# Merging the PE completion semaphores of the expert loop, with the vector engine's output step moved one trip later

A Trainium2 kernel in raw Bass, reviewed for correctness before it was run.

## The reference

~~~python
import numpy as np
import jax
import jax.numpy as jnp
def _softmax(x, axis=-1):
    return jax.nn.softmax(x, axis=axis)
def _gelu(x):
    return jax.nn.gelu(x, approximate=True)
def _silu(x):
    return jax.nn.silu(x)
def _sigmoid(x):
    return jax.nn.sigmoid(x)
def _layernorm(x, axis=-1, eps=1e-05):
    m = jnp.mean(x, axis=axis, keepdims=True)
    v = jnp.var(x, axis=axis, keepdims=True)
    return (x - m) / jnp.sqrt(v + eps)
def _scatter_add(tgt, idx, src, axis=0):
    return tgt.at[idx].add(src)
def _segment_sum(src, seg, n):
    return jax.ops.segment_sum(src, seg, n)
kernel_name = 'mk_macaron_d1_jaxref_r8_a8f6b9'
def setup_inputs(seed: int=0):
    np.random.seed(seed)
    _w = jnp.asarray
    def _L0_attn_setup():
        import jax, jax.numpy as jnp
        import numpy as np
        B, L = (2, 512)
        D_MODEL, D_INNER, D_STATE, D_CONV, DT_RANK = (128, 256, 16, 4, 64)
        EPS = 1e-05
        key = jax.random.key(seed)
        ks = jax.random.split(key, 8)
        s = lambda k, shape, scale=0.02: jax.random.normal(k, shape, jnp.float32) * scale
        A_init = jnp.tile(jnp.arange(1, D_STATE + 1, dtype=jnp.float32), (D_INNER, 1))
        return {'x': jax.random.normal(ks[0], (B, L, D_MODEL), jnp.float32), 'W_in': s(ks[1], (D_MODEL, 2 * D_INNER)), 'conv_w': s(ks[2], (D_INNER, D_CONV), 0.2), 'conv_b': jnp.zeros((D_INNER,), jnp.float32), 'W_x': s(ks[3], (D_INNER, DT_RANK + 2 * D_STATE)), 'W_dt': s(ks[4], (DT_RANK, D_INNER), 0.1), 'b_dt': jnp.full((D_INNER,), -4.6, jnp.float32), 'A_log': jnp.log(A_init), 'D_skip': jnp.ones((D_INNER,), jnp.float32), 'W_out': s(ks[5], (D_INNER, D_MODEL)), 'ln_g': jnp.ones((D_MODEL,), jnp.float32), 'ln_b': jnp.zeros((D_MODEL,), jnp.float32)}
    _L0_attn_in = _L0_attn_setup()
    def _L0_ffn_setup():
        import jax, jax.numpy as jnp
        import numpy as np
        B, S, DIM, FFN, E = (4, 256, 128, 512, 8)
        key = jax.random.key(seed)
        k0, k1, k2, k3 = jax.random.split(key, 4)
        scale = 0.02
        return {'hidden_states': jax.random.normal(k0, (B, S, DIM), jnp.float32), 'router_w': jax.random.normal(k1, (DIM, E), jnp.float32) * scale, 'router_b': jnp.zeros((E,), jnp.float32), 'w1': jax.random.normal(k2, (E, DIM, 2 * FFN), jnp.float32) * scale, 'w2': jax.random.normal(k3, (E, FFN, DIM), jnp.float32) * scale}
    _L0_ffn_in = _L0_ffn_setup()
    _d = {'L0_attn_x': _L0_attn_in['x'], 'L0_attn_W_in': _L0_attn_in['W_in'], 'L0_attn_conv_w': _L0_attn_in['conv_w'], 'L0_attn_conv_b': _L0_attn_in['conv_b'], 'L0_attn_W_x': _L0_attn_in['W_x'], 'L0_attn_W_dt': _L0_attn_in['W_dt'], 'L0_attn_b_dt': _L0_attn_in['b_dt'], 'L0_attn_A_log': _L0_attn_in['A_log'], 'L0_attn_D_skip': _L0_attn_in['D_skip'], 'L0_attn_W_out': _L0_attn_in['W_out'], 'L0_attn_ln_g': _L0_attn_in['ln_g'], 'L0_attn_ln_b': _L0_attn_in['ln_b'], 'L0_ffn_router_w': _L0_ffn_in['router_w'], 'L0_ffn_router_b': _L0_ffn_in['router_b'], 'L0_ffn_w1': _L0_ffn_in['w1'], 'L0_ffn_w2': _L0_ffn_in['w2']}
    _x0 = _d['L0_attn_x']
    _d['L0_attn_x'] = jax.random.normal(jax.random.fold_in(jax.random.key(seed), 1), (2, 1024, 128), dtype=_x0.dtype)
    del _x0
    return _d
def reference(L0_attn_x, L0_attn_W_in, L0_attn_conv_w, L0_attn_conv_b, L0_attn_W_x, L0_attn_W_dt, L0_attn_b_dt, L0_attn_A_log, L0_attn_D_skip, L0_attn_W_out, L0_attn_ln_g, L0_attn_ln_b, L0_ffn_router_w, L0_ffn_router_b, L0_ffn_w1, L0_ffn_w2):
    def _L0_attn_ref(x, W_in, conv_w, conv_b, W_x, W_dt, b_dt, A_log, D_skip, W_out, ln_g, ln_b):
        import jax, jax.numpy as jnp
        import numpy as np
        B, L = (2, 512)
        D_MODEL, D_INNER, D_STATE, D_CONV, DT_RANK = (128, 256, 16, 4, 64)
        EPS = 1e-05
        Bsz, Lseq, _ = x.shape
        xz = x @ W_in
        xc, z = jnp.split(xz, 2, axis=-1)
        xp = jnp.pad(xc, ((0, 0), (D_CONV - 1, 0), (0, 0)))
        xc = sum((xp[:, k:k + Lseq, :] * conv_w[:, k] for k in range(D_CONV))) + conv_b
        xc = jax.nn.silu(xc)
        dbl = xc @ W_x
        dt_r = dbl[..., :DT_RANK]
        Bm = dbl[..., DT_RANK:DT_RANK + D_STATE]
        Cm = dbl[..., DT_RANK + D_STATE:]
        dt = jax.nn.softplus(dt_r @ W_dt + b_dt)
        A = -jnp.exp(A_log)
        def step(h, inps):
            x_t, dt_t, B_t, C_t = inps
            dA = jnp.exp(dt_t[..., None] * A)
            h = dA * h + (dt_t * x_t)[..., None] * B_t[:, None, :]
            y_t = jnp.einsum('bds,bs->bd', h, C_t)
            return (h, y_t)
        h0 = jnp.zeros((Bsz, D_INNER, D_STATE), x.dtype)
        xs = (xc.transpose(1, 0, 2), dt.transpose(1, 0, 2), Bm.transpose(1, 0, 2), Cm.transpose(1, 0, 2))
        _, ys = jax.lax.scan(step, h0, xs)
        y = ys.transpose(1, 0, 2) + xc * D_skip
        y = y * jax.nn.silu(z)
        out = y @ W_out
        mu = out.mean(-1, keepdims=True)
        var = out.var(-1, keepdims=True)
        return (out - mu) / jnp.sqrt(var + EPS) * ln_g + ln_b
    def _L0_ffn_ref(hidden_states, router_w, router_b, w1, w2):
        import jax, jax.numpy as jnp
        import numpy as np
        B, S, DIM, FFN, E = (4, 256, 128, 512, 8)
        b, s, d = hidden_states.shape
        x = hidden_states.reshape(-1, d)
        logits = x @ router_w + router_b
        route = jax.nn.softmax(logits, axis=1)
        max_prob = jnp.max(route, axis=1, keepdims=True)
        max_ind = jnp.argmax(route, axis=1)
        out = jnp.zeros_like(x)
        num_experts = w1.shape[0]
        for e in range(num_experts):
            h = x @ w1[e]
            a, g = jnp.split(h, 2, axis=1)
            y = jax.nn.silu(a) * g @ w2[e]
            out = jnp.where((max_ind == e)[:, None], y, out)
        out = out * max_prob
        return out.reshape(b, s, d)
    x = L0_attn_x
    x = x + 0.5 * _L0_ffn_ref(_layernorm(x, axis=-1), L0_ffn_router_w, L0_ffn_router_b, L0_ffn_w1, L0_ffn_w2)
    x = x + _L0_attn_ref(_layernorm(x, axis=-1), L0_attn_W_in, L0_attn_conv_w, L0_attn_conv_b, L0_attn_W_x, L0_attn_W_dt, L0_attn_b_dt, L0_attn_A_log, L0_attn_D_skip, L0_attn_W_out, L0_attn_ln_g, L0_attn_ln_b)
    x = x + 0.5 * _L0_ffn_ref(_layernorm(x, axis=-1), L0_ffn_router_w, L0_ffn_router_b, L0_ffn_w1, L0_ffn_w2)
    return x
_drawn_inputs = setup_inputs
def setup_inputs(seed=0):
    import zlib
    import numpy as np
    out = dict(_drawn_inputs(seed))
    spreads = {'L0_attn_conv_b': (0.0, 0.1),
     'L0_attn_b_dt': (-4.599999904632568, 0.6),
     'L0_attn_D_skip': (1.0, 0.2),
     'L0_attn_ln_g': (1.0, 0.2),
     'L0_attn_ln_b': (0.0, 0.1),
     'L0_ffn_router_b': (0.0, 0.8)}
    factors = {'L0_attn_W_x': 8.0,
     'L0_attn_W_dt': 8.0,
     'L0_attn_A_log': 8.0,
     'L0_ffn_router_w': 8.0,
     'L0_ffn_w1': 8.0,
     'L0_ffn_w2': 8.0}
    for name, (base, spread) in spreads.items():
        noise = np.random.default_rng([zlib.crc32(name.encode()), seed]).standard_normal(out[name].shape)
        drawn = base * np.exp(spread * noise) if base else spread * noise
        out[name] = jnp.asarray(drawn.astype(out[name].dtype))
    for name, factor in factors.items():
        out[name] = (out[name] * factor).astype(out[name].dtype)
    return out
~~~

## The kernel before

This version passed the check below.

Parts that the change does not touch are left out, as marked.

~~~python
from contextlib import ExitStack
import concourse.bass as bass
from concourse import mybir
ALU = mybir.AluOpType
ACT = mybir.ActivationFunctionType
AX = mybir.AxisListType
F32 = mybir.dt.float32
BF16 = mybir.dt.bfloat16
I32 = mybir.dt.int32
U32 = mybir.dt.uint32
P = 128
EPS = 1e-5
GROUP = 4
def macaron_kernel(nc, x_in, W_in, conv_w, conv_b, W_x, W_dt, b_dt, A_log, D_skip, W_out, ln_g, ln_b,
                   router_w, router_b, w1, w2, out):
    B, L, D = x_in.shape
    N = B * L
    NT = N // P
    NG = NT // GROUP
    E = router_w.shape[1]
    F = w2.shape[1]
    FC = F // P
    DI = W_out.shape[0]
    NH = DI // P
    S = A_log.shape[1]
    TAPS = conv_w.shape[1]
    R = W_dt.shape[0]
    BC = R + 2 * S
    CH = 512
    NC = N // CH
    CPB = L // CH
    SLOT_TILES = (N + E * (P - 1)) // P
    PAD = TAPS - 1
    LOG_P = P.bit_length() - 1
    M_LOADS = 9 + 2 * NH
    RW = D + 4
    PROB, RSTD, SHIFT = D, D + 1, D + 2
    XS_RING, AHEAD, YS_RING = 10, 8, 4
    W1_RING, NORM_RING, TURN_RING, U_RING = 3, 4, 3, 3
    LAG = 2
    EARLY_EXPERTS = 5
    LATE_BEHIND = (2, 5, 8)
    FULL = N // P
    BIG = float(1 << 30)
    ds = bass.ds
    assert D == P and NH == 2 and E == 8 and 2 * S == 32 and SLOT_TILES % 2 == 1
    with ExitStack() as ctx:
        def sb(name, shape, dt=F32):
            return ctx.enter_context(nc.sbuf_tensor(name, shape, dt))
        def sem(name):
            return ctx.enter_context(nc.semaphore(name))
        token_rows = nc.dram_tensor("token_rows", (N, RW), F32).ap()
        c_rows = nc.dram_tensor("c_rows", (S, N), F32).ap()
        x_rows = nc.dram_tensor("x_rows", (N, D), F32).ap()
        B_diag = nc.dram_tensor("B_diag", (B, S, 2, P * P), F32).ap()
        ident = sb("ident", [P, P])
        centre = sb("centre", [P, P])
        earlier = sb("earlier", [P, P], BF16)
# ... lines 59 to 131 left out
        H_RING, DECAY_RING, SCALED_RING = 4, 4, 2
        C_RING, HC_RING = 3, 3
        TB = L // P
        ACT_TILES, DIAG_TILES, DIAG_RING = TB - 2, 2, 4
        assert (C_RING + HC_RING + CPB) * L == E * 2 * F and CPB == B == NH == 2
        phase = sb("phase", [P, NH * B * (PAD + L) + 16 * CH])
        def carve(*shapes):
# ... lines 139 to 150 left out
            return views
        xs_sb, xsn_sb, xsT_sb, w1_tile, gate_sb, u_sb, ys_sb, lanes, tiles1, tiles2 = carve(
            (P, XS_RING, RW), (P, NORM_RING, D), (P, TURN_RING, P), (P, W1_RING, 2 * F), (P, 2, F), (P, U_RING, F),
            (P, YS_RING, D),
            (P, NT * P // 2), (P, NT * SLOT_TILES // 2), (P, NT * 2 * SLOT_TILES // 2))
# ... lines 156 to 175 left out
        psum = ctx.enter_context(nc.psum_tensor("psum", [P, 8, 512], F32))
        loaded_x = [sem(f"loaded_x{g}") for g in range(NG)]
        loaded_small = sem("loaded_small")
        loaded_w = [sem("loaded_w_early"), sem("loaded_w_rest")]
        experts_landed = sem("experts_landed")
        loaded_m = sem("loaded_m")
        ident_ready = sem("ident_ready")
        centre_ready = sem("centre_ready")
        consts_ready = sem("consts_ready")
        pool_step = sem("pool_step")
        dve_step = sem("dve_step")
        pool_count, dve_count = [0], [0]
        def norm_sems(tag):
            return {n: sem(f"{tag}_{n}") for n in (
                "var_ready", "std_ready", "shift_ready", "xn_even", "xn_odd")}
        def ffn_sems(tag, n):
            xs_before = [16 * n * len(range(k, SLOT_TILES, XS_RING)) for k in range(XS_RING)]
            f = {n: sem(f"{tag}_{n}") for n in (
                "var_ready", "std_ready", "shift_ready", "xT_psum", "xT_ready", "logits_psum", "sub_ready",
                "expo_ready", "chosen_ready", "prefix_psum", "at_tile_ready", "at_lane_ready", "info_psum",
                "row_ready", "row_stored", "token_row_ready", "tile_expert_ready", "xsn_ready",
                "xsT_psum", "xsT_ready", "w1_ready", "h_a", "h_g", "gate_ready", "u_ready", "ys_psum",
                "ys_ready")}
            f["xs_loaded"], f["xs_before"] = xs_loaded, xs_before
            f["ys_stored"] = ys_stored
            f["ys_before"] = [16 * n * len(range(k, SLOT_TILES, YS_RING)) for k in range(YS_RING)]
            return f
        xs_loaded = [sem(f"xs_loaded{k}") for k in range(XS_RING)]
        ys_stored = [sem(f"ys_stored{k}") for k in range(YS_RING)]
        x_back = [sem(f"x_back{g}") for g in range(NG)]
        FF = [ffn_sems("ffn0", 0), ffn_sems("ffn1", 1)]
        FF[0].update({n: sem(f"ffn0_{n}") for n in ("router_psum", "router_ready")})
        M = {n: sem(f"m_{n}") for n in (
            "A_exp", "neg_A_ready", "pads_clear", "xc_psum", "z_psum", "xc_pre_ready", "silu_z_ready",
            "conv_step", "xc_ready", "proj_psum", "dtxT_dve", "hC_last", "v_psum", "soft_abs_ready", "soft_exp_ready",
            "soft_ln_ready", "round_ready", "dve_err_ready", "dve_log_ready", "dt_ready",
            "dtx_ready", "lifted", "bc_ready", "x_plus_b", "dtxT_psum", "dtxT_ready", "B_cols_psum", "B_cols_ready",
            "scaled_ready", "dBx_psum", "dA_ready", "scan_done", "hC_ready", "summed", "yz_ready", "yzT_psum", "yzT_ready", "o_psum",
            "w1_again", "W_centred", "o_squared", "o_std_ready", "o_scaled", "x_ready")}
        M["zeros_ready"], M["diag_clear"] = sem("m_zeros_ready"), sem("m_diag_clear")
        M["diag_stored"] = [sem(f"m_diag_stored{b}") for b in range(B)]
        M["diag_loaded"] = [sem(f"m_diag_loaded{r}") for r in range(DIAG_RING)]
        M["c_stored"] = [sem(f"m_c_stored{b}") for b in range(B)]
        M["C_loaded"] = [sem(f"m_C_loaded{r}") for r in range(C_RING)]
# ... lines 220 to 222 left out
        def norm_variance(dve, s, src, arrives, tiles):
            for j in range(tiles.start, tiles.stop):
                if arrives and j % GROUP == 0:
                    signal, count = arrives[j // GROUP]
                    dve.wait_ge(signal, count)
                last = nc.vector.bn_stats(stats[:, j, :], src(j))
            norm_spread(dve, s, last, tiles)
        def norm_spread(dve, s, last, tiles):
            chain(dve, last)
            mean_even, mean_odd, diff = stats[:, tiles, 1], stats[:, tiles, 4], mean_diff[:, tiles]
            nc.vector.tensor_tensor(mean_sum[:, tiles], mean_even, mean_odd, ALU.add)
# ... lines 234 to 253 left out
        ALL = slice(0, NT)
# ... lines 255 to 271 left out
        def keep_warm(count, bank):
            for _ in range(count):
                nc.tensor.matmul(psum[:, bank, 0:P], ident[:], ident[:], start=True, stop=True)
        def pool_chain(pool, instruction):
            pool_count[0] += 1
            instruction.then_inc(pool_step, 1)
            pool.wait_ge(pool_step, pool_count[0])
        by_token = "(j p) d -> p j d"
        def wait_scattered(sp, f):
            for k in range(YS_RING):
                sp.wait_ge(f["ys_stored"][k], f["ys_before"][k] + 16 * ((SLOT_TILES - 1 - k) // YS_RING + 1))
        def store_rows(sp, f):
            sp.wait_ge(f["row_ready"], 1)
            for g in range(0, NG, 2):
                store_group(nc.sync, f, g)
        def store_group(engine, f, g):
            engine.dma_start(token_rows[g * CH:(g + 1) * CH, :].rearrange(by_token, p=P),
                             x_tok[:, g * GROUP:(g + 1) * GROUP, :]).then_inc(f["row_stored"], 16)
        def ys_bank(t):
            return psum[:, 6 - t % 2, 0:D]
        def xsT_bank(t):
            return psum[:, 7 - 3 * (t % 2), 0:P]
        def ffn_gpsimd(pool, f, into):
            def gather(t):
                if t == FULL:
                    pool.wait_ge(f["token_row_ready"], 2)
                if t >= XS_RING:
                    pool.wait_ge(f["ys_ready"], t - XS_RING + 1)
                nc.gpsimd.indirect_dma_start(xs_sb[:, t % XS_RING, :], None, token_rows,
                                             bass.IndirectOffsetOnAxis(ap=token_row[:, t:t + 1], axis=0)
                                             ).then_inc(f["xs_loaded"][t % XS_RING], 16)
            def scatter(t):
                pool.wait_ge(f["ys_ready"], t + 1)
                nc.gpsimd.indirect_dma_start(into, bass.IndirectOffsetOnAxis(ap=token_row[:, t:t + 1], axis=0),
                                             ys_sb[:, t % YS_RING, :], None).then_inc(f["ys_stored"][t % YS_RING], 16)
            pool.wait_ge(f["row_stored"], 16 * NG)
            pool.wait_ge(f["token_row_ready"], 1)
            for t in range(AHEAD):
                gather(t)
            for t in range(SLOT_TILES):
                if t + AHEAD < SLOT_TILES:
                    gather(t + AHEAD)
                scatter(t)
        def ffn_vector(dve, f, arrives):
# ... lines 316 to 380 left out
            nc.vector.tensor_reduce(own_row[:], own.rearrange("p a t -> p t a"), AX.X, ALU.add)
            chain(dve, nc.vector.tensor_reduce(head_row[:], head.rearrange("p a t -> p t a"), AX.X, ALU.add))
            chain(dve, nc.vector.scalar_tensor_tensor(out=lent_row[:], in0=own_row[:], scalar=0.0, in1=head_row[:],
                                                      op0=ALU.is_equal, op1=ALU.mult))
            nc.vector.tensor_tensor(token_row[:, first], own_row[:, first], lent_row[:, first], ALU.add
                                    ).then_inc(f["token_row_ready"], 1)
            nc.vector.tensor_tensor(all_row[:], own_row[:], lent_row[:], ALU.add)
            nc.vector.tensor_copy(tile_expert[:, first], tile_expert_f[:, first])
            nc.vector.tensor_scalar(beyond[:], tile_expert_f[:, rest], float(E), None, ALU.is_equal)
            chain(dve, nc.vector.tensor_scalar(stand_in[:], tile_expert_f[:, again], -float(E), None, ALU.add))
            nc.vector.tensor_tensor(again_row[:], all_row[:, again], beyond[:], ALU.mult)
            chain(dve, nc.vector.tensor_tensor(stand_in[:], stand_in[:], beyond[:], ALU.mult))
            nc.vector.tensor_tensor(token_row[:, rest], all_row[:, rest], again_row[:], ALU.add
                                    ).then_inc(f["token_row_ready"], 1)
            nc.vector.tensor_tensor(tile_expert[:, rest], tile_expert_f[:, rest], stand_in[:], ALU.add
                                    ).then_inc(f["tile_expert_ready"], 1)
            def pick(t):
                e = nc.vector.value_load(tile_expert[0:1, t:t + 1], min_val=0, max_val=E - 1)
                if arrives:
                    dve.wait_ge(experts_landed, e + 1)
                if t >= W1_RING:
                    dve.wait_ge(f["h_g"], t - W1_RING + 1)
                nc.vector.tensor_copy(w1_tile[:, t % W1_RING, :], w1_sb[:, ds(e * (2 * F), 2 * F)]).then_inc(f["w1_ready"], 1)
            def gate(t):
                k = t % 2
                dve.wait_ge(f["gate_ready"], t + 1)
                dve.wait_ge(f["h_g"], t + 1)
                if t >= U_RING:
                    dve.wait_ge(f["ys_psum"], t - U_RING + 1)
                nc.vector.tensor_tensor(u_sb[:, t % U_RING, :], gate_sb[:, k, :], psum[:, 2 * k + 1, :],
                                        ALU.mult).then_inc(f["u_ready"], 1)
            def give(t):
                dve.wait_ge(f["ys_psum"], t + 1)
                dve.wait_ge(f["xs_loaded"][t % XS_RING], f["xs_before"][t % XS_RING] + 16 * (t // XS_RING + 1))
                if t >= YS_RING:
                    dve.wait_ge(f["ys_stored"][t % YS_RING], f["ys_before"][t % YS_RING] + 16 * (t // YS_RING))
                nc.vector.scalar_tensor_tensor(out=ys_sb[:, t % YS_RING, :], in0=ys_bank(t),
                                               scalar=xs_sb[:, t % XS_RING, PROB:PROB + 1],
                                               in1=xs_sb[:, t % XS_RING, 0:D], op0=ALU.mult, op1=ALU.add
                                               ).then_inc(f["ys_ready"], 1)
            dve.wait_ge(f["tile_expert_ready"], 1)
            if not arrives:
                dve.wait_ge(M["w1_again"], 16 * E)
            for t in range(W1_RING - 1):
                pick(t)
            for t in range(SLOT_TILES - 1):
                if t + W1_RING - 1 < SLOT_TILES:
                    pick(t + W1_RING - 1)
                gate(t)
                if t >= LAG:
                    give(t - LAG)
            give(SLOT_TILES - 3)
            gate(SLOT_TILES - 1)
            give(SLOT_TILES - 2)
            give(SLOT_TILES - 1)
        def ffn_scalar(act, f, centred):
            if centred:
                nc.scalar.preload_act_table(ACT.Sqrt)
                act.wait_ge(f["router_psum"], 1)
                nc.scalar.copy(router_c[:], psum[:, 5, 0:E]).then_inc(f["router_ready"], 1)
            for g in range(NG):
                act.wait_ge(f["xT_psum"], g + 1)
                nc.scalar.copy(xnT[:, g * CH:(g + 1) * CH], psum[:, g, :]).then_inc(f["xT_ready"], 1)
            if centred:
                act.wait_ge(consts_ready, 1)
            deviation(act, f)
            nc.scalar.preload_act_table(ACT.Exp)
            act.wait_ge(f["sub_ready"], 1)
            nc.scalar.activation(expo[:], logits[:], ACT.Exp).then_inc(f["expo_ready"], 1)
            nc.scalar.preload_act_table(ACT.Silu)
            act.wait_ge(f["row_ready"], 1)
            for g in range(1, NG, 2):
                store_group(nc.scalar, f, g)
            def norm(t):
                act.wait_ge(f["xs_loaded"][t % XS_RING], f["xs_before"][t % XS_RING] + 16 * (t // XS_RING + 1))
                if t >= NORM_RING:
                    act.wait_ge(f["xsT_psum"], t - NORM_RING + 1)
                xs = xs_sb[:, t % XS_RING, :]
                nc.scalar.activation(xsn_sb[:, t % NORM_RING, :], xs[:, 0:D], ACT.Identity, bias=xs[:, SHIFT:SHIFT + 1],
                                     scale=xs[:, RSTD:RSTD + 1]).then_inc(f["xsn_ready"], 1)
            def turn(t):
                act.wait_ge(f["xsT_psum"], t + 1)
                if t >= TURN_RING:
                    act.wait_ge(f["h_g"], t - TURN_RING + 1)
                nc.scalar.copy(xsT_sb[:, t % TURN_RING, :], xsT_bank(t)).then_inc(f["xsT_ready"], 1)
            def silu(t):
                act.wait_ge(f["h_a"], t + 1)
                if t >= 2:
                    act.wait_ge(f["u_ready"], t - 1)
                nc.scalar.activation(gate_sb[:, t % 2, :], psum[:, 2 * (t % 2), :], ACT.Silu).then_inc(f["gate_ready"], 1)
            norm(0)
            turn(0)
            norm(1)
            turn(1)
            norm(2)
            norm(3)
            for t in range(SLOT_TILES):
                silu(t)
                if t + 2 < SLOT_TILES:
                    turn(t + 2)
                if t + NORM_RING < SLOT_TILES:
                    norm(t + NORM_RING)
        def ffn_tensor(pe, f, arrives):
            if arrives:
                pe.wait_ge(loaded_small, 32)
                pe.wait_ge(centre_ready, 1)
                nc.tensor.matmul(psum[:, 5, 0:E], centre[:], router_sb[:], start=True, stop=True
                                 ).then_inc(f["router_psum"], 1)
            def turn_x(g):
                if arrives:
                    pe.wait_ge(arrives[g], 16)
                else:
                    pe.wait_ge(M["x_ready"], GROUP * (g + 1))
                for k in range(GROUP):
                    last = nc.tensor.transpose(psum[:, g, k * P:(k + 1) * P], x_row(g * GROUP + k), ident[:])
                last.then_inc(f["xT_psum"], 1)
            def score(g):
                pe.wait_ge(f["xT_ready"], g + 1)
                if arrives and g == 0:
                    pe.wait_ge(f["router_ready"], 1)
                for j in range(g * GROUP, (g + 1) * GROUP):
                    nc.tensor.matmul(psum[:, 4, j * E:(j + 1) * E], xnT[:, j * P:(j + 1) * P], router_c[:],
                                     start=True, stop=True).then_inc(f["logits_psum"], 1)
            turn_x(0)
            turn_x(1)
            if arrives:
# ... lines 507 to 511 left out
                score(1)
            else:
                score(0)
                score(1)
# ... lines 516 to 522 left out
            flat = chosen[:].rearrange("p e j -> p (e j)")
            nc.tensor.matmul(psum[:, 6, 0:E * NT], ones[:], flat, start=True, stop=True).then_inc(f["prefix_psum"], 1)
            nc.tensor.matmul(psum[:, 5, 0:E * NT], before_less[:], flat, start=True, stop=True).then_inc(f["prefix_psum"], 1)
            pe.wait_ge(f["at_tile_ready"], 1)
            for j in range(NT):
                pe.wait_ge(f["at_lane_ready"], j // GROUP + 1)
                i, k = divmod(j, 2)
                own_and_head = (at_lane[:, i, :, k], 7), (at_lane[:, i, 0:1, k].broadcast_to([P, P]), 6)
                for lanes_of, bank in own_and_head:
                    last = nc.tensor.matmul(psum[:, bank, 0:2 * SLOT_TILES], lanes_of,
                                            at_tile[:, :, i, :, k],
                                            start=(j == 0), stop=(j == NT - 1))
            last.then_inc(f["info_psum"], 1)
            keep_warm(9, 0)
            pe.wait_ge(f["token_row_ready"], 1)
            keep_warm(11, 0)
            pe.wait_ge(f["tile_expert_ready"], 1)
            def turn(t):
                pe.wait_ge(f["xsn_ready"], t + 1)
                if t >= 2:
                    pe.wait_ge(f["xsT_ready"], t - 1)
                nc.tensor.transpose(xsT_bank(t), xsn_sb[:, t % NORM_RING, :], ident[:]).then_inc(f["xsT_psum"], 1)
            def hidden(t, part):
                k = t % 2
                if part == 0:
                    pe.wait_ge(f["xsT_ready"], t + 1)
                    pe.wait_ge(f["w1_ready"], t + 1)
                if t >= 2:
                    pe.wait_ge(f["u_ready" if part else "gate_ready"], t - 1)
                for c in range(FC):
                    last = nc.tensor.matmul(psum[:, 2 * k + part, c * P:(c + 1) * P],
                                            w1_tile[:, t % W1_RING, part * F + c * P:part * F + (c + 1) * P],
                                            xsT_sb[:, t % TURN_RING, :], start=True, stop=True)
                last.then_inc(f["h_g" if part else "h_a"], 1)
            def down(t):
                e = nc.tensor.value_load(tile_expert[0:1, t:t + 1], min_val=0, max_val=E - 1)
                pe.wait_ge(f["u_ready"], t + 1)
                if t >= 2:
                    pe.wait_ge(f["ys_ready"], t - 1)
                for c in range(FC):
                    last = nc.tensor.matmul(ys_bank(t), u_sb[:, t % U_RING, c * P:(c + 1) * P],
                                            w2_sb[:, ds(e * (FC * D) + c * D, D)], start=(c == 0), stop=(c == FC - 1))
                last.then_inc(f["ys_psum"], 1)
            turn(0)
            for t in range(SLOT_TILES - 1):
                hidden(t, 0)
                if not t:
                    turn(1)
                hidden(t, 1)
                if t + 2 < SLOT_TILES:
                    turn(t + 2)
                if t >= LAG:
                    down(t - LAG)
            hidden(SLOT_TILES - 1, 0)
            down(SLOT_TILES - 3)
            hidden(SLOT_TILES - 1, 1)
            down(SLOT_TILES - 2)
            down(SLOT_TILES - 1)
        with nc.Block(no_gpsimd_drain=True) as block:
            @block.sync
            def _(sp):
                sp.dma_start(router_sb[:], router_w).then_inc(loaded_small, 16)
                sp.dma_start(router_b_sb[:], router_b.partition_broadcast(P)).then_inc(loaded_small, 16)
                for g in range(NG):
# ... lines 587 to 621 left out
            def _(pool):
                pool_chain(pool, nc.gpsimd.memset(ident[:], 0.0))
                nc.gpsimd.affine_select(out=ident[:], in_=ident[:], compare_op=ALU.not_equal, fill=1.0, base=0,
                                        pattern=[[-1, P]], channel_multiplier=1).then_inc(ident_ready, 1)
                pool.wait_ge(ident_ready, 1)
                nc.gpsimd.tensor_scalar(centre[:], ident[:], -1.0 / D, None, ALU.add).then_inc(centre_ready, 1)
                nc.gpsimd.memset(x_tok[:, :, SHIFT + 1:RW], 0.0)
                nc.gpsimd.memset(eps_sb[:], EPS)
# ... lines 630 to 660 left out
            def _(act):
                ffn_scalar(act, FF[0], True)
            @block.tensor
            def _(pe):
                pe.wait_ge(ident_ready, 1)
# ... lines 666 to 671 left out
        SLOTS = 2
        dBx_bank = [two_banks(2 * (1 - slot)) for slot in range(SLOTS)]
        Y_AT = 2 * SLOTS
# ... lines 675 to 677 left out
        O_PARTS = [(0, GROUP), (GROUP, GROUP), (2 * GROUP, GROUP), (3 * GROUP, 2), (NT - 2, 2)]
        def o_rows(j, count=1):
            bank = Y_AT + 1 if j >= NT - 2 else j // GROUP
            return psum[:, bank, j % GROUP * D:(j % GROUP + count) * D]
        SKIP_BEHIND = range(8, 8 + 2 * TB, 2)
        LAST = 2
        UNITS = [(b, s, h) for b in range(B) for s in range(S) for h in range(NH)]
        PAIRS = [(b, s) for b in range(B) for s in range(S)]
        K = len(UNITS)
        KB = K // B
# ... lines 688 to 692 left out
        EARLY_STATES = 3
        def diagonal(b, states, t):
            first = B_diag[b, states.start, t, 0:1]
            return bass.AP(first.tensor, first.offset, [[P + 1, P], [2 * P * P, states.stop - states.start], [1, 1]])
        def recurrence_sync(sp):
            def store_C(b):
# ... lines 699 to 706 left out
            def load_diagonals(j):
                b, s = PAIRS[j]
                stores = 1 if b or s < EARLY_STATES else 2
                sp.wait_ge(M["diag_stored"][b], 16 * DIAG_TILES * stores)
                if j == 2:
# ... lines 712 to 750 left out
        def soft(c):
            return soft_early[:, c] if c < CPB else soft_late[:, c - CPB]
        def rounded(c):
            nc.vector.wait_ge(M["soft_exp_ready"], c + 1)
            nc.vector.tensor_scalar(log_err[:, c], soft(c), 1.0, -1.0, ALU.add, ALU.add).then_inc(M["round_ready"], 1)
        def lifted(c):
            nc.scalar.wait_ge(M["soft_exp_ready"], c + 1)
            nc.scalar.activation(log_err[:, c], soft(c), ACT.Identity, bias=1.0).then_inc(M["lifted"], 1)
        def times_x(engine, c):
            engine.tensor_tensor(soft(c), dt[:, :, chunk[c]], xc[:, :, chunk[c]], ALU.mult
                                    ).then_inc(M["dtx_ready"], 1)
        def exponential(c):
# ... lines 763 to 778 left out
        def turn_B(b, turned):
            nc.tensor.wait_ge(M["bc_ready"], CPB * (b + 1))
            for j in range(TB):
                c, q = divmod(b * TB + j, GROUP)
                last = nc.tensor.transpose(turned[:, j * 2 * S:(j + 1) * 2 * S],
                                           proj_sb[R:BC, c, q * P:(q + 1) * P], ident[R:BC, R:BC])
            last.then_inc(M["B_cols_psum"], 1)
        def turn_dtx(c, turned):
            nc.tensor.wait_ge(M["dtx_ready"], c + 1)
            for j in range(GROUP):
                for h in range(NH):
                    at = (j * NH + h) * P
                    last = nc.tensor.transpose(turned[:, at:at + P], soft(c)[:, h, j * P:(j + 1) * P], ident[:])
            last.then_inc(M["dtxT_psum"], 1)
        def recurrence_vector(dve):
            def gate(g):
# ... lines 795 to 819 left out
            for q in range(CPB):
                gate((B - 1) * CPB + q)
            def scale_part(part):
                first, count = O_PARTS[part]
                dve.wait_ge(M["o_squared"], first + count)
                rows = xn_tok[:, first * D:(first + count) * D].rearrange("p (j d) -> p j d", d=D)
# ... lines 826 to 839 left out
            def add_rows(b):
                dve.wait_ge(M["x_plus_b"], b + 1)
                dve.wait_ge(M["o_scaled"], 2 if b == 0 else len(O_PARTS))
                for j in range(b * TB, (b + 1) * TB):
                    nc.vector.scalar_tensor_tensor(out=x_row(j), in0=xn_tok[:, j * D:(j + 1) * D],
                                                   scalar=o_rstd[:, j:j + 1], in1=x_row(j), op0=ALU.mult,
                                                   op1=ALU.add).then_inc(M["x_ready"], 1)
            def row_stats(tiles):
                for j in tiles:
                    dve.wait_ge(M["x_ready"], j + 1)
                    last = nc.vector.bn_stats(stats[:, j, :], x_row(j))
                return last
            scale_part(0)
            scale_part(1)
# ... lines 854 to 865 left out
        def recurrence_scalar(act):
# ... lines 867 to 886 left out
            def hold_yzT(g):
                act.wait_ge(M["yzT_psum"], g + 1)
                nc.scalar.copy(yzT[:, :, chunk[g]].rearrange("p h (j t) -> p j h t", t=P),
                               yzT_bank[g].rearrange("p (j h t) -> p j h t", j=GROUP, h=NH)
                               ).then_inc(M["yzT_ready"], 1)
            def squares(part):
                first, count = O_PARTS[part]
                act.wait_ge(M["o_psum"], part + 1)
                for j in range(first, first + count):
                    nc.scalar.activation(dt[:, 0, j * D:(j + 1) * D], o_rows(j), ACT.Square,
# ... lines 897 to 931 left out
        def recurrence_tensor(pe):
            def inject(k):
# ... lines 934 to 937 left out
                for t in range(ACT_TILES):
                    pe.wait_ge(M["scaled_ready"], ACT_TILES * j + t + 1)
                    nc.tensor.transpose(dBx_bank[k % SLOTS][:, t * P:(t + 1) * P],
                                        scaled[j % SCALED_RING][:, t, h * P:(h + 1) * P], ident[:])
                if k == 0:
                    pe.wait_ge(M["dtxT_ready"], 2)
# ... lines 944 to 946 left out
                for t in range(DIAG_TILES):
                    at = ACT_TILES + t
                    last = nc.tensor.matmul(dBx_bank[k % SLOTS][:, at * P:(at + 1) * P],
                                            dtxT[:, b * TB + at, h * P:(h + 1) * P], diag[j % DIAG_RING][:, t, :],
                                            start=True, stop=True)
                last.then_inc(M["dBx_psum"], 1)
            def y_at(t, h):
                return psum[:, Y_AT + t // 2, (t % 2) * NH * P + h * P:(t % 2) * NH * P + (h + 1) * P]
            def add(k):
# ... lines 956 to 958 left out
                if k >= K - LAST:
                    pe.wait_ge(M["hC_last"], k - K + LAST + 1)
                else:
                    pe.wait_ge(M["hC_ready"], k + 1)
                for t in range(TB):
                    mm = nc.tensor.matmul(y_at(t, h), hC[:, k % HC_RING, t * P:(t + 1) * P], ident[:], is_transpose=True,
                                          start=not s and not h and t % 2 == 0, stop=k % KB == KB - 1 and t % 2 == 1)
                mm.then_inc(M["summed"], 1)
            def skip(b, t):
                for h in range(NH):
                    nc.tensor.matmul(y_at(t, h), xc[:, h, b * L + t * P:b * L + (t + 1) * P], D_diag[:, h, :],
                                     start=False, stop=False)
            def turn_yz(g):
# ... lines 972 to 976 left out
                for j in range(GROUP):
                    for h in range(NH):
                        at = (j * NH + h) * P
                        last = nc.tensor.transpose(yzT_bank[g][:, at:at + P], silu_z[:, g * GROUP + j, h * P:(h + 1) * P],
                                                   ident[:])
                last.then_inc(M["yzT_psum"], 1)
            def project(c):
                pe.wait_ge(M["yzT_ready"], c + 1)
# ... lines 985 to 987 left out
                for j in range(c * GROUP, (c + 1) * GROUP):
                    for h in range(NH):
                        mm = nc.tensor.matmul(o_rows(j), yzT[:, h, j * P:(j + 1) * P], W_out_sb[:, h, :],
                                              start=(h == 0), stop=(h == NH - 1))
                    if any(j + 1 == first + count for first, count in O_PARTS):
# ... lines 993 to 1037 left out
        XN_VECTOR, XN_SCALAR = (0, 2, 3, 5, 7), (1, 4, 6)
        HALF = NT // B
        batch_tiles = [slice(b * HALF, (b + 1) * HALF) for b in range(B)]
        with nc.Block(no_gpsimd_drain=True) as block:
# ... lines 1042 to 1068 left out
            def _(dve):
# ... lines 1070 to 1082 left out
                for c in range(NC):
                    b, q = divmod(c, CPB)
                    for tap in range(TAPS):
                        for h in range(NH):
                            shifted = xc_pre[:, h, b, q * CH + tap:q * CH + tap + CH]
                            w = conv_w_sb[:, h, tap:tap + 1]
                            if tap == 0:
                                dve.wait_ge(M["xc_pre_ready"], NH * c + h + 1)
                                step = nc.vector.tensor_scalar(xc[:, h, chunk[c]], shifted, w, conv_b_sb[:, h:h + 1],
                                                               ALU.mult, ALU.add)
                            else:
                                dve.wait_ge(M["conv_step"], NH * (TAPS * c + tap - 1) + h + 1)
                                step = nc.vector.scalar_tensor_tensor(
# ... lines 1096 to 1106 left out
                def give_back(c):
                    dve.wait_ge(M["soft_ln_ready"], c + 1)
                    dve.wait_ge(M["dve_err_ready"], c + 1)
                    nc.vector.tensor_tensor(dt[:, :, chunk[c]], dt[:, :, chunk[c]], log_err[:, c],
                                            ALU.add if c < CPB else ALU.subtract).then_inc(M["dve_log_ready"], 1)
                def delta(c):
                    dve.wait_ge(M["dve_log_ready"], c + 1)
# ... lines 1114 to 1116 left out
                for h in range(NH):
                    nc.vector.tensor_scalar(D_diag[:, h, :], ident[:], D_skip_sb[:, h:h + 1], None, ALU.mult)
                dve.wait_ge(M["A_exp"], 1)
                nc.vector.tensor_scalar(neg_A[:], A_sb[:].rearrange("p h s -> p (h s)"), -1.0, None, ALU.mult
# ... lines 1121 to 1138 left out
            def _(act):
# ... lines 1140 to 1213 left out
                recurrence_scalar(act)
            @block.tensor
            def _(pe):
                pe.wait_ge(loaded_m, 16 * M_LOADS)
                keep_warm(16, 0)
                def turn_xn(g):
                    pe.wait_ge(M["norm"]["xn_even"], sum(j < (g + 1) * GROUP for j in XN_VECTOR))
                    pe.wait_ge(M["norm"]["xn_odd"], sum(j < (g + 1) * GROUP for j in (*XN_SCALAR, *range(HALF, NT))))
                    for k in range(GROUP):
                        j = g * GROUP + k
                        last = nc.tensor.transpose(psum[:, NG + g, k * P:(k + 1) * P], xn_tok[:, j * D:(j + 1) * D],
                                                   ident[:])
                    last.then_inc(M["norm"]["xnT_psum"], 1)
                def inner(c):
                    pe.wait_ge(M["norm"]["xnT_ready"], c + 1)
                    if c >= 2:
                        pe.wait_ge(M["xc_pre_ready"], (c - 1) * NH)
                    for h in range(NH):
                        nc.tensor.matmul(psum[:, 2 * (c % 2) + h, :], W_in_sb[:, h * P:(h + 1) * P],
                                         xnT[:, chunk[c]], start=True, stop=True).then_inc(M["xc_psum"], 1)
                def gates(c):
# ... lines 1235 to 1237 left out
                    for j in range(GROUP):
                        tile = c * GROUP + j
                        mm = nc.tensor.matmul(psum[:, NG + 2 * (c % 2) + j // 2, j % 2 * DI:(j % 2 + 1) * DI],
                                              xnT[:, tile * P:(tile + 1) * P], W_in_sb[:, DI:2 * DI],
                                              start=True, stop=True)
# ... lines 1243 to 1255 left out
                def project(c):
                    pe.wait_ge(M["xc_ready"], c + 1)
                    if c < 2:
                        pe.wait_ge(M["xc_pre_ready"], NH * 3)
                    else:
                        pe.wait_ge(M["bc_ready"], c - 1)
                    for h in range(NH):
                        mm = nc.tensor.matmul(psum[0:BC, c % 2, :], W_x_sb[:, h, :], xc[:, h, chunk[c]],
                                              start=(h == 0), stop=(h == NH - 1))
                    mm.then_inc(M["proj_psum"], 1)
# ... lines 1266 to 1290 left out
_NAMES = ["attn_x", "attn_W_in", "attn_conv_w", "attn_conv_b", "attn_W_x", "attn_W_dt", "attn_b_dt", "attn_A_log",
          "attn_D_skip", "attn_W_out", "attn_ln_g", "attn_ln_b", "ffn_router_w", "ffn_router_b", "ffn_w1", "ffn_w2"]
def kernel(**inputs):
# ... lines 1294 to 1298 left out
    for name in _NAMES:
        a = np.ascontiguousarray(inputs["L0_" + name])
        arrays[name] = a
        args.append(nc.dram_tensor(name, a.shape, mybir.dt.from_np(a.dtype), kind="ExternalInput").ap())
    shape = inputs["L0_attn_x"].shape
    args.append(nc.dram_tensor("out", shape, F32, kind="ExternalOutput").ap())
# ... lines 1305 to 1308 left out
~~~

## The change

The change cuts the semaphore increments that the PE makes per expert tile. The four counters `xsT_psum`, `h_g`, `h_a` and `ys_psum` become two, `turned_and_g` and `a_and_down`. Because the PE finishes its work in program order, the next transpose also announces the gate half of a hidden tile, and the next first half announces a finished down projection. Only the last tiles, which have no such successor, carry increments of their own, and `give` moves one trip later on the vector engine so that its new signal has come by then.

~~~diff
--- before.py
+++ after.py
@@ -193,10 +193,9 @@
             f = {n: sem(f"{tag}_{n}") for n in (
                 "var_ready", "std_ready", "shift_ready", "xT_psum", "xT_ready", "logits_psum", "sub_ready",
                 "expo_ready", "chosen_ready", "prefix_psum", "at_tile_ready", "at_lane_ready", "info_psum",
                 "row_ready", "row_stored", "token_row_ready", "tile_expert_ready", "xsn_ready",
-                "xsT_psum", "xsT_ready", "w1_ready", "h_a", "h_g", "gate_ready", "u_ready", "ys_psum",
-                "ys_ready")}
+                "turned_and_g", "xsT_ready", "w1_ready", "a_and_down", "gate_ready", "u_ready", "ys_ready")}
             f["xs_loaded"], f["xs_before"] = xs_loaded, xs_before
             f["ys_stored"] = ys_stored
             f["ys_before"] = [16 * n * len(range(k, SLOT_TILES, YS_RING)) for k in range(YS_RING)]
             return f
@@ -290,8 +289,17 @@
         def ys_bank(t):
             return psum[:, 6 - t % 2, 0:D]
         def xsT_bank(t):
             return psum[:, 7 - 3 * (t % 2), 0:P]
+        END = SLOT_TILES - 1
+        def wait_turned(engine, f, t):
+            engine.wait_ge(f["turned_and_g"], t + 1)
+        def wait_g(engine, f, t):
+            engine.wait_ge(f["turned_and_g"], t + LAG + 1)
+        def wait_a(engine, f, t):
+            engine.wait_ge(f["a_and_down"], t + 1)
+        def wait_down(engine, f, t):
+            engine.wait_ge(f["a_and_down"], t + LAG + 2)
         def ffn_gpsimd(pool, f, into):
             def gather(t):
                 if t == FULL:
                     pool.wait_ge(f["token_row_ready"], 2)
@@ -398,20 +406,20 @@
                 e = nc.vector.value_load(tile_expert[0:1, t:t + 1], min_val=0, max_val=E - 1)
                 if arrives:
                     dve.wait_ge(experts_landed, e + 1)
                 if t >= W1_RING:
-                    dve.wait_ge(f["h_g"], t - W1_RING + 1)
+                    wait_g(dve, f, t - W1_RING)
                 nc.vector.tensor_copy(w1_tile[:, t % W1_RING, :], w1_sb[:, ds(e * (2 * F), 2 * F)]).then_inc(f["w1_ready"], 1)
             def gate(t):
                 k = t % 2
                 dve.wait_ge(f["gate_ready"], t + 1)
-                dve.wait_ge(f["h_g"], t + 1)
+                wait_g(dve, f, t)
                 if t >= U_RING:
-                    dve.wait_ge(f["ys_psum"], t - U_RING + 1)
+                    wait_down(dve, f, t - U_RING)
                 nc.vector.tensor_tensor(u_sb[:, t % U_RING, :], gate_sb[:, k, :], psum[:, 2 * k + 1, :],
                                         ALU.mult).then_inc(f["u_ready"], 1)
             def give(t):
-                dve.wait_ge(f["ys_psum"], t + 1)
+                wait_down(dve, f, t)
                 dve.wait_ge(f["xs_loaded"][t % XS_RING], f["xs_before"][t % XS_RING] + 16 * (t // XS_RING + 1))
                 if t >= YS_RING:
                     dve.wait_ge(f["ys_stored"][t % YS_RING], f["ys_before"][t % YS_RING] + 16 * (t // YS_RING))
                 nc.vector.scalar_tensor_tensor(out=ys_sb[:, t % YS_RING, :], in0=ys_bank(t),
@@ -425,11 +433,12 @@
                 pick(t)
             for t in range(SLOT_TILES - 1):
                 if t + W1_RING - 1 < SLOT_TILES:
                     pick(t + W1_RING - 1)
+                if t > LAG:
+                    give(t - LAG - 1)
                 gate(t)
-                if t >= LAG:
-                    give(t - LAG)
+            give(SLOT_TILES - 4)
             give(SLOT_TILES - 3)
             gate(SLOT_TILES - 1)
             give(SLOT_TILES - 2)
             give(SLOT_TILES - 1)
@@ -453,19 +462,19 @@
                 store_group(nc.scalar, f, g)
             def norm(t):
                 act.wait_ge(f["xs_loaded"][t % XS_RING], f["xs_before"][t % XS_RING] + 16 * (t // XS_RING + 1))
                 if t >= NORM_RING:
-                    act.wait_ge(f["xsT_psum"], t - NORM_RING + 1)
+                    wait_turned(act, f, t - NORM_RING)
                 xs = xs_sb[:, t % XS_RING, :]
                 nc.scalar.activation(xsn_sb[:, t % NORM_RING, :], xs[:, 0:D], ACT.Identity, bias=xs[:, SHIFT:SHIFT + 1],
                                      scale=xs[:, RSTD:RSTD + 1]).then_inc(f["xsn_ready"], 1)
             def turn(t):
-                act.wait_ge(f["xsT_psum"], t + 1)
+                wait_turned(act, f, t)
                 if t >= TURN_RING:
-                    act.wait_ge(f["h_g"], t - TURN_RING + 1)
+                    wait_g(act, f, t - TURN_RING)
                 nc.scalar.copy(xsT_sb[:, t % TURN_RING, :], xsT_bank(t)).then_inc(f["xsT_ready"], 1)
             def silu(t):
-                act.wait_ge(f["h_a"], t + 1)
+                wait_a(act, f, t)
                 if t >= 2:
                     act.wait_ge(f["u_ready"], t - 1)
                 nc.scalar.activation(gate_sb[:, t % 2, :], psum[:, 2 * (t % 2), :], ACT.Silu).then_inc(f["gate_ready"], 1)
             norm(0)
@@ -540,9 +549,9 @@
             def turn(t):
                 pe.wait_ge(f["xsn_ready"], t + 1)
                 if t >= 2:
                     pe.wait_ge(f["xsT_ready"], t - 1)
-                nc.tensor.transpose(xsT_bank(t), xsn_sb[:, t % NORM_RING, :], ident[:]).then_inc(f["xsT_psum"], 1)
+                nc.tensor.transpose(xsT_bank(t), xsn_sb[:, t % NORM_RING, :], ident[:]).then_inc(f["turned_and_g"], 1)
             def hidden(t, part):
                 k = t % 2
                 if part == 0:
                     pe.wait_ge(f["xsT_ready"], t + 1)
@@ -552,18 +561,22 @@
                 for c in range(FC):
                     last = nc.tensor.matmul(psum[:, 2 * k + part, c * P:(c + 1) * P],
                                             w1_tile[:, t % W1_RING, part * F + c * P:part * F + (c + 1) * P],
                                             xsT_sb[:, t % TURN_RING, :], start=True, stop=True)
-                last.then_inc(f["h_g" if part else "h_a"], 1)
+                if part == 0:
+                    last.then_inc(f["a_and_down"], 1)
+                elif t + LAG >= SLOT_TILES:
+                    last.then_inc(f["turned_and_g"], 1)
             def down(t):
                 e = nc.tensor.value_load(tile_expert[0:1, t:t + 1], min_val=0, max_val=E - 1)
                 pe.wait_ge(f["u_ready"], t + 1)
                 if t >= 2:
                     pe.wait_ge(f["ys_ready"], t - 1)
                 for c in range(FC):
                     last = nc.tensor.matmul(ys_bank(t), u_sb[:, t % U_RING, c * P:(c + 1) * P],
                                             w2_sb[:, ds(e * (FC * D) + c * D, D)], start=(c == 0), stop=(c == FC - 1))
-                last.then_inc(f["ys_psum"], 1)
+                if t >= END - LAG:
+                    last.then_inc(f["a_and_down"], 1)
             turn(0)
             for t in range(SLOT_TILES - 1):
                 hidden(t, 0)
                 if not t:
~~~

## The check

The check is the build for the chip, then a run in the instruction-level simulator with its race detector on. The run must end, and the outputs must be finite and agree with the reference within bounds. The ways it can end:

A. it passes
B. a data race: two accesses to the same memory (SBUF, PSUM or DRAM) that nothing orders, a PSUM bank conflict among them
C. a semaphore race: a wait that different increments can meet, or an increment or clear that is not ordered with a wait and can change what the wait sees
D. deadlock or hang: instructions wait on each other for ever, whether the build finds the cycle, the simulator stops, or the run times out
E. NaN or inf turns up in an output or on the way
F. wrong values: finite, but they differ from the reference by more than the check allows
G. a read of memory that was never written or still holds another tile's data, or an access out of bounds
H. the build refuses the kernel: no space, an operand or instruction that the hardware rules do not allow, or a check of the builder such as low-precision accumulation
I. the chip stops the program with an error

## The review, before the run

Constants: N = 2048, so `SLOT_TILES` = 3064 // 128 = 23, `END` = 22 and `LAG` = 2. Call `turned_and_g` T and `a_and_down` A. Only the PE increments either, and each FFN has its own pair.

**Counts on T.** `turn(0)` gives 1, `turn(1)` gives 2, and trip t issues `turn(t+2)`, giving t+3. So `wait_turned(t)` at t+1 is met by exactly `turn(t)`. `wait_g(t)` needs t+3, which is `turn(t+2)`, issued straight after `hidden(t, 1)`. The last transpose is `turn(22)` in trip 20, T = 23. The condition `t + LAG >= SLOT_TILES` first holds at t = 21, so `hidden(21, 1)` gives 24 and `hidden(22, 1)` gives 25. These match `wait_g(21)` and `wait_g(22)`.

**Counts on A.** `hidden(t, 0)` gives t+1 for every t up to 22, since no earlier `down` increments. The loop ends with `down(19)`, and `t >= END - LAG` starts at 20. The tail is `hidden(22, 0)` = 23, `down(20)` = 24, `down(21)` = 25, `down(22)` = 26. `wait_down(t)` needs t+4. For t ≤ 19 that is `hidden(t+3, 0)`, which follows `down(t)` of trip t+2. For 20, 21 and 22 it is the down itself. `wait_a(22)` needs 23, which is correct.

**Order behind a borrowed signal.** A later PE instruction now vouches for an earlier one. The Trainium skill's page "TensorE: Matmul & The Clock Gate" says matmuls start and complete in program order. The old `last.then_inc` on the final one of several matmuls relied on the same thing.

**Buffers reused.**
- `w1_tile`: `pick(t)` waits T ≥ t, so `turn(t-1)`, after `hidden(t-3, 1)`. Safe.
- `xsT_sb`: `turn` on ACT waits T ≥ t+1, which is after `hidden(t-2, 1)`. Safe.
- `xsn_sb`: `wait_turned(t-4)`, as before.
- `u_sb`: `gate(t)` waits A ≥ t+1, so `hidden(t, 0)`, after `down(t-3)`. Safe.
- `ys_bank`: `down(t)` still waits `ys_ready` ≥ t-1, that is `give(t-2)`; the banks alternate 6 and 5, so no PE write meets a DVE read.
- Hidden banks 0 to 3 and transpose banks 7 and 4: the PE-side waits are unchanged.
- `xs_sb` and `ys_sb`: gather and scatter still follow `ys_ready`, and `give` still waits `ys_stored`.

**Deadlock.** This is the real risk, since waits now ask for later PE work.
- `give(t-3)`, before `gate(t)` in DVE trip t, needs `hidden(t, 0)`. That needs `pick(t)` (DVE trip t-2), `silu(t-2)`, ACT `turn(t)` (ACT trip t-2), and the earlier `down(t-3)`.
- `down(t-3)` needs `gate(t-3)` and `give(t-5)`, both in earlier DVE trips.
- `gate(t)` needs `turn(t+2)`: `norm(t+2)`, ACT `turn(t)` and `hidden(t, 1)`, which needs `gate(t-2)`. None needs `gate(t)`.
- `pick(t+2)` needs `turn(t+1)`, behind `gate(t-3)`. Fine.
- The gathers that feed `norm` need gives several trips back.

Start: `gate(0)` needs T ≥ 3, and `norm(2)` is issued before `silu(0)`. Safe.

Tail on DVE: `give(18)`, `gate(21)`, `give(19)`, `give(20)`, `gate(22)`, `give(21)`, `give(22)`. `down(20)` needs `give(18)`, `down(21)` needs `give(19)` and `gate(21)`, and `hidden(22, 1)` needs `gate(20)`. `gate(22)` then sees T = 25, and `down(22)` follows. No cycle. Every tile is given once: 0 to 18 in the loop, 19 to 22 after it.

**Values and layout.** No operand, shape, dtype or accumulation flag changes, and the arithmetic per tile is the same. `value_load` of the expert index keeps its place on each engine.

**Least trusted place.** The parts left out, chiefly the sync queue with `LATE_BEHIND`. A use of a removed name there would fail the build. A late expert load waiting on `ys_ready` would see it one trip later relative to `pick`. Every visible use is converted, and nothing shown points to either case.

Chances: A 90%, B 2%, C 2%, D 3%, E 0.5%, F 1%, G 0.5%, H 1%, I 0%.

Forecast: A.

## The result

The version passed the check. It also gave the right result on a Trainium2 chip.

## Why

The version passed the build, the simulator and its race detector, and gave the right result on a chip. No run of a slipped variant is shown, so each slip below is worked out from the code and not run.

**A later instruction vouches for an earlier one.** Both merged counters are raised only by the PE, and each FFN has its own pair. The Trainium skill's page "PSUM — Partial Sum Buffer" says matmuls start and complete in program order, so PSUM writes land in issue order. A transpose is a matmul in a special mode, so the increment of `turn(t+2)` cannot come before `hidden(t, 1)` has finished.

**The offset of `wait_g`.** `turn(0)` makes `turned_and_g` 1 and `turn(1)` makes it 2. PE trip t, up to trip 20, then makes it t+3 through `turn(t + 2)`, which stands after `hidden(t, 1)`. `engine.wait_ge(f["turned_and_g"], t + LAG + 1)` asks for exactly t+3. With `t + LAG` it would be met by `turn(t+1)`, which comes before `hidden(t, 1)`, and `gate(t)` could read `psum[:, 2 * k + 1, :]` while the PE still writes it.

**The offset of `wait_down`.** `a_and_down` is t+1 after `hidden(t, 0)`. In the PE's code `down(t)`, for t up to 19, stands in trip t+2, behind `hidden(t+2, 0)`, which raises the counter to t+3. The next increment, from `hidden(t+3, 0)`, is the first that proves `down(t)` is done, hence `t + LAG + 2`, which is t+4. One less and `give(t)` could read `ys_bank(t)` before the PE has filled it.

**The end, where no successor exists.** With 23 tiles the last transpose leaves `turned_and_g` at 23. `elif t + LAG >= SLOT_TILES:` holds for tiles 21 and 22, which give 24 and 25, the values their `wait_g` asks for. With `>` only tile 22 would increment, the counter would stop at 24, and the wait of `gate(22)` for 25 would never be met.

On the other counter, `if t >= END - LAG:` starts at tile 20. The tail runs `hidden(22, 0)` at 23, then `down(20)`, `down(21)` and `down(22)` at 24, 25 and 26. Starting at tile 19 would make the counter 23 before `hidden(22, 0)`. Then `silu(22)`, whose `wait_a` asks for 23, could read its bank too early.

**No circular wait.** In DVE trip t, `give(t - LAG - 1)` stands before `gate(t)` and waits for `hidden(t, 0)`. On the PE that stands behind `down(t-3)`, which needs `gate(t-3)` and `give(t-5)`, both earlier in the DVE's code. `gate(t)` waits for `turn(t+2)`, behind `hidden(t, 1)`, or for tiles 21 and 22 for `hidden(t, 1)` itself, which needs `gate(t-2)`, earlier again.

The Pool side closes too. `gather(t+2)` stands behind `scatter(t-7)`, which needs `give(t-7)`, earlier in the DVE's code than `give(t-3)`.

**Each tile is given once.** The loop covers 0 to 18 and the four calls after it cover 19 to 22. Without the added `give(SLOT_TILES - 4)` there would be 22 increments of `ys_ready`, and `scatter(22)`, which waits for 23, would hang.

**Not settled.** By the counts, leaving `give` at its old place would not close a cycle; it would only hold the vector engine until the PE's next trip. That is not run. Nothing shown says whether the change saves time, and a pass does not show that every wait is needed.

## On a chip

A simulator pass leaves open whether the silicon retires PE work in the order on which the borrowed signals rest. The Trainium skill's page "PSUM — Partial Sum Buffer" states that order, and the one reported chip run gave the right result, which agrees with it but does not test every timing.

## The review in hindsight

The review forecast A and was right. The deciding step was the count of both counters through the tail: "The tail is `hidden(22, 0)` = 23, `down(20)` = 24, `down(21)` = 25, `down(22)` = 26", set against `wait_a`, `wait_down` and `wait_g` for the last tiles. That is where the steady rule of borrowing the successor's signal ends.

It also tied the scheme to in-order completion on the PE, and placed the waits of `give`, `gate` and `pick`, and the work they need, in code order before ruling out a deadlock.

One step was thinner than the rest: "The gathers that feed `norm` need gives several trips back." It gave no numbers and did not mention that a gather on the Pool queue also stands behind an earlier scatter. Counted out, `gather(t+2)` stands behind `scatter(t-7)`, which needs `give(t-7)`, so the conclusion holds.

## What to carry to other kernels

When one counter takes over the signals of two kinds of work on one engine, write the counter's value after every increment in code order, and check that each wait's value is first reached after the work it stands for. Do this separately for the last trips, where the successor that carried the signal is missing. Borrowing a signal from a later instruction that has not itself waited for the earlier one rests on the engine completing in order, which the skill states for matmuls on the PE. Then check that no engine waits for later work that itself needs something behind that wait in the engine's own queue.
